# A change to a kernel

A Trainium2 kernel in raw Bass. Each change is traced through the code before it is run; then its result is given, and at the end why.

## The inputs

From the reference program:

~~~python
kernel_name = 'mk_conv_preact_d2_conv_nhwc192_42a537'
~~~

The reference program's inputs, by name, type and shape:

~~~text
x: float32 [4, 32, 32, 192]
L0_conv_W_in: float32 [192, 768]
L0_conv_conv_w: float32 [384, 1, 3, 3]
L0_conv_conv_b: float32 [384]
L0_conv_W_x: float32 [384, 44]
L0_conv_W_dt: float32 [12, 384]
L0_conv_b_dt: float32 [384]
L0_conv_A_log: float32 [384, 16]
L0_conv_D_param: float32 [384]
L0_conv_W_out: float32 [384, 192]
L0_conv_gamma: float32 [384]
L0_conv_beta: float32 [384]
L1_conv_W_in: float32 [192, 384]
L1_conv_b_in: float32 [384]
L1_conv_conv_w: float32 [384, 1, 3, 3]
L1_conv_ln_g: float32 [384]
L1_conv_ln_b: float32 [384]
L1_conv_W_out: float32 [384, 192]
L1_conv_b_out: float32 [192]
~~~

## The kernel

This version passes the check below. Parts that the changes do not touch are left out, as marked.

~~~python
from contextlib import ExitStack
import concourse.bass as bass
from concourse import mybir
F32 = mybir.dt.float32
I32 = mybir.dt.int32
ALU = mybir.AluOpType
ACT = mybir.ActivationFunctionType
AX = mybir.AxisListType
NB, HH, WW, DM = 4, 32, 32, 192
DI, NS, RK = 384, 16, 12
PX = HH * WW
NPOS = NB * PX
P = 128
CT = DI // P
MP, MT = 96, DM // 96
NX = 512
HP, WP = HH + 2, WW + 2
XD = RK + 2 * NS
GN_EPS, LN_EPS = 1e-5, 1e-5
DECAY, GAIN = 0.6, 0.4
TC = 32
NDIR = 4
SEG = NDIR * NB
# ... lines 24 to 32 left out
INNER = {"conv_w0": CT * 9, "conv_w1": CT * 9, "w_x": CT * XD, "a_log": CT * NS, "w_out0": CT * DM, "w_out1": CT * DM,
# ... lines 34 to 36 left out
def unpack(packed, columns):
    parts, at = {}, 0
    for name, n in columns.items():
        tiles = 1 if name in ("ident", "group_avg") else CT if columns is INNER else MT
# ... lines 41 to 67 left out
def group_norm(nc, t, name, src, dst):
    with ExitStack() as ctx:
        sem = lambda what: ctx.enter_context(nc.semaphore(f"{name}_{what}"))
        sb = lambda what, shape: ctx.enter_context(nc.sbuf_tensor(f"{name}_{what}", shape, F32))
        stats = sb("stats", [MP, MT, NB, PX // NX, 6])
        channel = sb("channel", [MP, MT, NB, 2])
# ... lines 74 to 77 left out
        stats_done, channel_done = sem("stats_done"), sem("channel_done")
        mean_ready, spread_step, var_ready = sem("mean_ready"), sem("spread_step"), sem("var_ready")
# ... lines 80 to 116 left out
def project_and_convolve(nc, t, name, xn, w_in, b_in, conv_w, conv_b, finish, dst):
    VEC, TEN = (0, 1), 2
    TAPS = [(i, j) for i in range(3) for j in range(3)]
    with ExitStack() as ctx:
        sem = lambda what: ctx.enter_context(nc.semaphore(f"{name}_{what}"))
        pad = [ctx.enter_context(nc.sbuf_tensor(f"{name}_pad{c}", [P, HP, WP], F32)) for c in range(CT)]
        diag = ctx.enter_context(nc.sbuf_tensor(f"{name}_diag", [P, len(TAPS), P], F32))
        proj = [ctx.enter_context(nc.psum_tensor(f"{name}_proj{c}", [P, HH, WW], F32)) for c in range(CT)]
        conv_ps = ctx.enter_context(nc.psum_tensor(f"{name}_conv", [P, HH, WW], F32))
# ... lines 126 to 129 left out
        conv_ready, finished = sem("conv_ready"), sem("finished")
# ... lines 131 to 139 left out
        def _(pe):
            for s in (*padded, finished):
                pe.sem_inc(s, 1)
            with pe.Fori(0, NB) as b:
                for c in (TEN, *VEC):
                    pe.wait_ge(padded[c], b + 1)
                    for h0, h1 in HALVES:
                        for k in range(MT):
                            last = pe.matmul(proj[c][:, h0:h1, :], w_in[:, k, c * P:(c + 1) * P],
# ... lines 149 to 153 left out
                for h0, h1 in HALVES:
                    for k, (i, j) in enumerate(TAPS):
                        last = pe.matmul(conv_ps[:, h0:h1, :], diag[:, k, :], pad[TEN][:, h0 + i:h1 + i, j:j + WW],
# ... lines 157 to 209 left out
def after(eng, semaphore, count):
    if not isinstance(count, int) or count > 0:
        eng.wait_ge(semaphore, count)
def selective_scans(nc, t, u, y):
    with ExitStack() as ctx:
        sem = lambda what: ctx.enter_context(nc.semaphore(f"ssm_{what}"))
        sb = lambda what, shape, dt=F32: ctx.enter_context(nc.sbuf_tensor(f"ssm_{what}", shape, dt))
# ... lines 217 to 227 left out
        gate = sb("gate", [P, CT, SEG, TC])
# ... lines 229 to 239 left out
        ps_bc = ctx.enter_context(nc.psum_tensor("ssm_ps_bc", [P, 2, 2, SEG, TC], F32))
        ps_x = ctx.enter_context(nc.psum_tensor("ssm_ps_x", [P, SEG * TC], F32))
# ... lines 242 to 249 left out
        tanh_done, gate_ready, gated = pair("tanh_done"), pair("gate_ready"), pair("gated")
# ... lines 251 to 257 left out
        def at_ends(v, k, forward, backward):
            whole = v[:, :, :, :]
            (parts, tile, seg) = whole.ap[0], whole.ap[1], whole.ap[2]
            tiles = [[tile[0], len(k)]] if len(k) > 1 else []
# ... lines 262 to 266 left out
        before = lambda c, n: c * (NS - 1) + n - 1
# ... lines 268 to 291 left out
        def _(pool):
# ... lines 293 to 304 left out
            def work(c):
                pool.wait_ge(dt_ready, c + 1)
                for r in range(NDIR):
                    pool.tensor_tensor(dtu[:, :, segs(r), :], dt[:, :, segs(r), 1:1 + TC], along(u, c, r), ALU.mult
                                       ).then_inc(dtu_ready, 1)
                settle(pool, dtu_ready, NDIR * c + NDIR)
                unit(c, 0, 0, c)
# ... lines 312 to 318 left out
        def _(act):
            act.activation(a_neg[:, :, :], t.a_log, ACT.Exp).then_inc(a_exp, 1)
            def unit(n, g, count):
                for k in range(CT):
                    if g:
                        act.wait_ge(scanned[1][k], 2 * count + 1)
                    act.activation(gate[:, k, :, :], cum[:, k, :, 1:1 + TC], ACT.Tanh, bias=t.half_log_guard[:, :],
                                   scale=a_half[:, k, bass.ds(n, 1)]).then_inc(tanh_done[g][k], 1)
# ... lines 327 to 329 left out
            def work(c):
                act.wait_ge(xdbl_ready, c + 1)
                act.activation(xd[:, :], ps_x[0:XD, :], ACT.Copy).then_inc(xd_copied, 1)
                for k in range(CT):
                    act.wait_ge(pre_ready, CT * c + k + 1)
                    act.activation(gate[:, k, :, :], ps_y[:, k, :, :], ACT.Abs, bias=t.b_dt[:, k:k + 1]).then_inc(abs_done, 1)
                act.wait_ge(abs_done, CT * c + CT)
                act.activation(gate[:, :, :, :], gate[:, :, :, :], ACT.Exp, scale=-1.0).then_inc(exp_done, 1)
                act.wait_ge(exp_done, c + 1)
                act.activation(dtu[:, :, :, :], gate[:, :, :, :], ACT.Ln, bias=1.0).then_inc(ln_done, 1)
                act.wait_ge(a_steps, 3)
                act.wait_ge(cum_ready, 2 * CT * c + 2 * CT)
                unit(0, 0, c)
# ... lines 343 to 348 left out
        def _(pe):
            for s in (*scanned[1], *summed[1], added):
                pe.sem_inc(s, 1)
            def spread(n, parity, g):
                for j in range(2):
                    row = RK + j * NS + n
                    last = pe.matmul(ps_bc[:, parity, j, :, :], t.ident[0:XD, row:row + 1].broadcast_to([XD, P]), xd[:, :],
# ... lines 356 to 362 left out
            def work(c):
                pe.wait_ge(added, NDIR * c + 1)
                for r in range(NDIR):
                    for k in range(CT):
                        last = pe.matmul(ps_x[0:XD, r * NB * TC:(r + 1) * NB * TC], t.w_x[:, k, :], along(u, c, r, k),
                                         start=(k == 0), stop=(k == CT - 1))
                last.then_inc(xdbl_ready, 1)
                pe.wait_ge(xd_copied, c + 1)
                for k in range(CT):
                    pe.matmul(ps_y[:, k, :, :], t.w_dt[:, k * P:(k + 1) * P], xd[0:RK, :], start=True, stop=True
                              ).then_inc(pre_ready, 1)
                spread(0, 0, 0)
                pe.wait_ge(setup, SETUP)
                pe.wait_ge(score_ready, c + 1)
                for j in range(2):
                    last = pe.matmul(ps_x[0:1, j * P:(j + 1) * P], score[:, j:j + 1], t.ident, start=True, stop=True)
                last.then_inc(score_rows, 1)
                add_up(0, c)
# ... lines 381 to 388 left out
        def _(dve):
# ... lines 390 to 412 left out
            def unit(n, parity, g, count):
                for k in range(CT):
# ... lines 415 to 417 left out
                    dve.tensor_tensor(drive[:, k, :, 1:1 + TC], gate[:, k, :, :], ps_bc[:, parity, 0, :, :], ALU.mult
# ... lines 419 to 424 left out
                    dve.tensor_tensor(hc[:, k, :, :], h[:, k, :, 1:1 + TC], ps_bc[:, parity, 1, :, :], ALU.mult
                                      ).then_inc(hc_ready[g][k], 1)
                    dve.tensor_copy(halves(carry[:, n, k, :]), at_ends(h, [k], *END)).then_inc(saved[g][k], 1)
            def work(c):
                for k in range(CT):
                    dve.wait_ge(abs_done, CT * c + k + 1)
                    dve.tensor_scalar(dt[:, k, :, 1:1 + TC], ps_y[:, k, :, :], t.b_dt[:, k:k + 1], 0.0, ALU.add, ALU.max
# ... lines 432 to 434 left out
                dve.tensor_scalar(drive[:, :, :, 1:1 + TC], gate[:, :, :, :], 1.0, -1.0, ALU.add, ALU.add).then_inc(dt_steps, 1)
                dve.wait_ge(dt_steps, 7 * c + 5)
                dve.tensor_tensor(drive[:, :, :, 1:1 + TC], gate[:, :, :, :], drive[:, :, :, 1:1 + TC], ALU.subtract).then_inc(dt_steps, 1)
                dve.wait_ge(ln_done, c + 1)
                dve.wait_ge(dt_steps, 7 * c + 6)
                dve.tensor_tensor(drive[:, :, :, 1:1 + TC], drive[:, :, :, 1:1 + TC], dtu[:, :, :, :], ALU.add).then_inc(dt_steps, 1)
                dve.wait_ge(dt_steps, 7 * c + 7)
                dve.tensor_tensor(dt[:, :, :, 1:1 + TC], dt[:, :, :, 1:1 + TC], drive[:, :, :, 1:1 + TC], ALU.add).then_inc(dt_ready, 1)
# ... lines 443 to 448 left out
                for j in range(2):
                    dve.tensor_tensor(slowest[:, j, :], a_slow[:, j, :], min_cum[:, :], ALU.mult).then_inc(score_steps, 1)
# ... lines 451 to 458 left out
            def rest(c):
                for k in range(CT):
                    settle(dve, summed[0][k], c + 1)
                states(dve, lambda n, parity: unit(n, parity, 1, before(c, n)))
                for k in range(CT):
                    dve.wait_ge(summed[1][k], before(c, NS) + 1)
                    dve.wait_ge(saved[1][k], before(c, NS))
                dve.memset(spare[:, 0:1], 0.0)
            def close(c):
# ... lines 468 to 470 left out
                    settle(dve, saved[0][k], c + 1)
                for place, r in enumerate(sorted(range(NDIR), key=lambda r: r not in BY_ROW)):
                    if place == NDIR // 2:
                        dve.wait_ge(added, NDIR * c + place + 1)
# ... lines 475 to 480 stand in the diff
    ROWS = HH // 2
    RING = 12
    SCAN_STEPS = 4 * CT + 2
    MIX_X = (1 + GAIN / 2) / (GAIN / 4 * (1 - DECAY ** 2))
    with ExitStack() as ctx:
        sem = lambda what: ctx.enter_context(nc.semaphore(f"t_{what}"))
        sb = lambda what, shape: ctx.enter_context(nc.sbuf_tensor(f"t_{what}", shape, F32))
        psum = lambda what, shape: ctx.enter_context(nc.psum_tensor(f"t_{what}", shape, F32))
        whole_u = u[:, :, :, :, :].rearrange("p b k h w -> p (b k h w)")
        x = whole_u[0:MP, 0:MT * NPOS].rearrange("p (k b n) -> p k b n", k=MT, b=NB)
        turned = whole_u[:, MT * NPOS:MT * NPOS + CT * PX].rearrange("p (k w h) -> p k w h", k=CT, w=WW)
        factor = whole_u[:, MT * NPOS + CT * PX:].rearrange("p (l i) -> p l i", i=WW)
        xz, xn = sb("xz", [MP, MT, PX]), sb("xn", [MP, MT, PX])
# ... lines 494 to 500 stand in the diff
        shift, spare = sb("shift", [MP, MT]), sb("spare", [1, 64])
        mean_ps, var_ps = psum("mean_ps", [P, NX]), psum("var_ps", [P, NX])
        out_ps = psum("out_ps", [MP, MT, NX])
        ring = psum("ring", [P, 2, NX])
        conv_ps = psum("conv_ps", [P, 2, ROWS, WW])
        group_ps = conv_ps[0:MP, 0, 0, 0:MT]
        borders, diags, factors, shift_product, shift_ready = (
            sem("borders"), sem("diags"), sem("factors"), sem("shift_product"), sem("shift_ready"))
        sum_y_done, mean_ready, centred, squared = sem("sum_y_done"), sem("mean_ready"), sem("centred"), sem("squared")
        sum_square_done, var_ready, log_done, rstd_ready = (
            sem("sum_square_done"), sem("var_ready"), sem("log_done"), sem("rstd_ready"))
        scaled, gated, projected, out_read = sem("scaled"), sem("gated"), sem("projected"), sem("out_read")
        xz_ready, ring_ready, ring_read = sem("xz_ready"), sem("ring_ready"), sem("ring_read")
        stats_done, channel_done, group_steps = sem("stats_done"), sem("channel_done"), sem("group_steps")
        group_mean_ready, group_var_ready, group_log, group_rstd_ready = (
            sem("group_mean_ready"), sem("group_var_ready"), sem("group_log"), sem("group_rstd_ready"))
        xn_ready = sem("xn_ready")
# ... lines 518 to 524 stand in the diff
        rows = lambda half: slice(half * ROWS, (half + 1) * ROWS)
        part = lambda b, half, k=slice(None): y[:, b, k, rows(half), :]
        line = lambda b, half, k: part(b, half, k).rearrange("p h w -> p (h w)")
# ... lines 528 to 530 left out
        def pad_item(i, c, half):
            return RING * i + 2 * CT + 2 * c + half
        def gate_n(i, half):
            return 4 * i - 2 + half if not isinstance(i, int) or i else half
        def final_n(i, half):
            return 4 * i + half if not isinstance(i, int) or i < NB else 4 * i - 2 + half
        places = iter(range(64))
        def free_place():
            place = next(places)
            return spare[:, place:place + 1]
# ... lines 541 to 546 stand in the diff
                sp.dma_start(x[:, :, b, :], d["x"].rearrange("(k p) (b n) -> p k b n", p=MP, b=NB)[:, :, b, :]
                             ).then_inc(sems.x_again[b], 16)
            for b in range(NB):
                sp.wait_ge(out_read, 2 * final_n(b + 1, 1) + 2)
                sp.dma_start(out.rearrange("(k p) (b n) -> p k b n", p=MP, b=NB)[:, :, b, :], x[:, :, b, :]
                             ).then_inc(sems.out_done, 16)
            sp.wait_ge(sems.out_done, 16 * NB)
# ... lines 554 to 596 stand in the diff
                act.activation(square[:, :, :], lines(b, half), ACT.Square).then_inc(squared, 1)
            def reciprocal_std(n):
                act.wait_ge(var_ready, n + 1)
                after(act, scaled, CT * n)
                act.activation(rstd[:, :], var_ps[:, :], ACT.Ln, bias=eps).then_inc(log_done, 1)
                act.wait_ge(log_done, n + 1)
                act.activation(rstd[:, :], rstd[:, :], ACT.Exp, scale=-0.5).then_inc(rstd_ready, 1)
            def silu_z(i, half):
                for c in range(CT):
                    j = z_item(0, half, c)
                    act.wait_ge(ring_ready, z_item(i, half, c) + 1)
                    after(act, gated, CT * (2 * i + half - 1) + c + 1)
                    act.activation(gate[:, c, :], ring[:, j % 2, :], ACT.Silu).then_inc(ring_read, 1)
            def group_rstds(i):
                act.wait_ge(group_var_ready, i + 1)
                act.activation(spread[:, :], group_ps, ACT.Ln, bias=t.gn_eps[0:MP, :]).then_inc(group_log, 1)
                act.wait_ge(group_log, i + 1)
                act.activation(group_rstd[:, :], spread[:, :], ACT.Exp, scale=-0.5).then_inc(group_rstd_ready, 1)
            def pad_image(i):
                for c in range(CT):
                    for half in range(2):
                        j = pad_item(0, c, half)
                        act.wait_ge(ring_ready, pad_item(i, c, half) + 1)
                        if c == TEN:
                            after(act, conv_ready, 2 * i)
                        else:
                            after(act, taps_done[c], len(TAPS) * i)
                        act.activation(pad[c][:, 1 + half * ROWS:1 + (half + 1) * ROWS, 1:1 + WW],
                                       ring[:, j % 2, :].rearrange("p (h w) -> p h w", w=WW), ACT.Identity,
                                       bias=t.b_in1[:, c:c + 1]).then_inc(ring_read, 1)
            def finish_conv(i, half):
                act.wait_ge(conv_ready, 2 * i + half + 1)
                after(act, ema_steps[1], (2 * CT + 1) * i - CT - 1)
                act.activation(y[:, i, TEN, rows(half), :], conv_ps[:, half, :, :], ACT.Copy).then_inc(conv_read, 1)
                act.activation(turned[:, TEN, :, rows(half)].rearrange("p w h -> p h w"), conv_ps[:, half, :, :], ACT.Copy
                               ).then_inc(conv_read, 1)
            def turn(i, c):
                act.wait_ge(taps_done[c], len(TAPS) * (i + 1))
                after(act, ema_steps[1], (2 * CT + 1) * i - CT - 1)
                carry_waits_act()
                act.activation(turned[:, c, :, :].rearrange("p w h -> p h w"), y[:, i, c, :, :], ACT.Copy
                               ).then_inc(turned_ready, 1)
            def gate_part(i):
# ... lines 640 to 658 stand in the diff
                finish_conv(0, half)
            for c in VEC:
# ... lines 661 to 682 stand in the diff
                        last = pe.matmul(ring[:, j % 2, :], t.w_in0[:, k, DI + c * P:DI + (c + 1) * P], xz[:, k, cols(half)],
                                         start=(k == 0), stop=(k == MT - 1))
                    last.then_inc(ring_ready, 1)
            def project(b, half, n, w):
                after(pe, out_read, 2 * n)
                for m in range(MT):
                    for k in range(CT):
                        last = pe.matmul(out_ps[:, m, :], w[:, k, m * MP:(m + 1) * MP], part(b, half, k),
                                         start=(k == 0), stop=(k == CT - 1))
                last.then_inc(projected, 1)
            def project_gate(i, half):
                pe.wait_ge(gated, CT * (2 * i + half + 1))
                project(i, half, gate_n(i, half), t.w_out0)
            def project_final(b, half, n):
                pe.wait_ge(scaled, CT * (n + 1))
                project(b, half, n, t.w_out1)
            def group_sums(i):
                pe.wait_ge(channel_done, MT * (i + 1))
                after(pe, conv_read, 4 * i)
# ... lines 702 to 737 stand in the diff
                                     start=(k == 0), stop=(k == CT - 1))
# ... lines 739 to 762 stand in the diff
        def _(dve):
            def normalise_for_z(b):
                after(dve, ring_ready, RING * (b - 1) + 2 * CT)
                for k in range(MT):
                    dve.tensor_scalar(xz[:, k, :], x[:, k, b, :], t.gn_mean[:, k, bass.ds(b, 1)], t.gn_rstd[:, k, bass.ds(b, 1)],
                                      ALU.subtract, ALU.mult).then_inc(xz_ready, 1)
            def centre(b, half, n):
                dve.wait_ge(mean_ready, n + 1)
                dve.tensor_tensor(lines(b, half), lines(b, half), mean_ps[:, None, :].broadcast_to([P, CT, NX]), ALU.subtract
                                  ).then_inc(centred, 1)
            def scale(b, half, n, gamma):
                dve.wait_ge(rstd_ready, n + 1)
                for k in range(CT):
                    here = line(b, half, k)
                    dve.scalar_tensor_tensor(here, here, gamma[:, k:k + 1], rstd[:, :], ALU.mult, ALU.mult).then_inc(scaled, 1)
            def apply_gate(i, half):
                for k in range(CT):
                    here = line(i, half, k)
                    dve.wait_ge(ring_read, z_item(i, half, k) + 1)
                    dve.wait_ge(scaled, CT * gate_n(i, half) + k + 1)
                    dve.scalar_tensor_tensor(here, here, t.beta0[:, k:k + 1], gate[:, k, :], ALU.add, ALU.mult).then_inc(gated, 1)
            def residual_gate(i, half):
                dve.wait_ge(projected, gate_n(i, half) + 1)
                here = x[:, :, i, cols(half)]
                dve.tensor_tensor(here, out_ps[:, :, :], here, ALU.add).then_inc(out_read, 2)
            def residual_final(b, half, n):
                dve.wait_ge(projected, n + 1)
# ... lines 790 to 805 stand in the diff
                dve.wait_ge(group_steps, 4 * i + 1)
                dve.tensor_tensor(spread[:, :], channel[:, :, 0], group_mean[:, :], ALU.subtract).then_inc(group_steps, 1)
                dve.wait_ge(group_steps, 4 * i + 2)
                dve.tensor_tensor(spread[:, :], spread[:, :], spread[:, :], ALU.mult).then_inc(group_steps, 1)
                dve.wait_ge(group_steps, 4 * i + 3)
                dve.tensor_tensor(spread[:, :], spread[:, :], channel[:, :, 1], ALU.add).then_inc(group_steps, 1)
            def normalise_for_local(i):
                dve.wait_ge(group_rstd_ready, i + 1)
                after(dve, ring_ready, RING * i)
# ... lines 815 to 823 stand in the diff
                        dve.scalar_tensor_tensor(here, window, t.conv_w1[:, c, k:k + 1], here, ALU.mult, ALU.add
                                                 ).then_inc(taps_done[c], 1)
                    else:
                        dve.tensor_scalar(here, window, t.conv_w1[:, c, k:k + 1], None, ALU.mult).then_inc(taps_done[c], 1)
            zeros_first = factor.rearrange("p l i -> p (l i)")
            def ema_forward(b, axis):
                if axis == 0:
                    dve.wait_ge(conv_read, 4 * (b + 1))
                    for c in VEC:
# ... lines 833 to 839 stand in the diff
                                           source.rearrange("p l i -> p (l i)"), 0.0, ALU.mult, ALU.add).then_inc(ema_steps[axis], 1)
            def ema_backward(b, axis):
                done = (2 * CT + 1) * b + CT
                dve.wait_ge(ema_steps[axis], done)
                last = ema[axis][:, :, :, WW - 1]
                dve.tensor_scalar(last, last, 1 / (1 - DECAY ** 2), None, ALU.mult).then_inc(ema_steps[axis], 1)
                dve.wait_ge(ema_steps[axis], done + 1)
                for k in range(CT):
                    line_back = ema[axis][:, k, :, :].rearrange("p l i -> p (l i)")[:, ::-1]
                    dve.tensor_tensor_scan(line_back, zeros_first, line_back, 0.0, ALU.mult, ALU.add).then_inc(ema_steps[axis], 1)
            def mix_rows(b):
# ... lines 851 to 879 stand in the diff
            dve.wait_ge(factors, 2)
# ... lines 881 to 913 stand in the diff
                scale(last, half, n + half, t.gamma1)
            for half in range(2):
                residual_final(last, half, n + half)
def build(nc, d, out):
    with ExitStack() as ctx:
        sb = lambda name, shape, dt=F32: ctx.enter_context(nc.sbuf_tensor(name, shape, dt))
        sem = lambda name: ctx.enter_context(nc.semaphore(name))
        sems = Names()
        sems.x_in = [sem(f"x_in{b}") for b in range(NB)]
        sems.x_again = [sem(f"x_again{b}") for b in range(NB)]
        sems.params, sems.fills, sems.out_done = sem("params"), sem("fills"), sem("out_done")
# ... lines 925 to 935 left out
        t.gamma0, t.beta0, t.gamma1, t.beta1 = inner["gamma0"], inner["beta0"], inner["gamma1"], inner["beta1"]
        t.w_in0, t.w_in1, t.b_out1, t.group_avg = model["w_in0"], model["w_in1"], model["b_out1"], model["group_avg"]
# ... lines 938 to 940 left out
def stages(nc, t, sems, d, out, u, y):
    with nc.sbuf_tensor("xn0", [MP, MT, NB, PX], F32) as xn:
        t.x = xn
        load(nc, t, sems, d)
        group_norm(nc, t, "gn0", xn, xn)
        project_and_convolve(nc, t, "conv0", xn, t.w_in0, None, t.conv_w0, t.conv_b0, ACT.Silu, u)
    selective_scans(nc, t, u, y)
    gate_mix_and_project(nc, t, sems, d, out, y, u)
_SOURCES = {"conv_w0": "L0_conv_conv_w", "conv_w1": "L1_conv_conv_w", "w_x": "L0_conv_W_x", "a_log": "L0_conv_A_log",
            "w_out0": "L0_conv_W_out", "w_out1": "L1_conv_W_out", "conv_b0": "L0_conv_conv_b", "b_dt": "L0_conv_b_dt",
            "d_skip": "L0_conv_D_param", "gamma0": "L0_conv_gamma", "beta0": "L0_conv_beta", "b_in1": "L1_conv_b_in",
            "gamma1": "L1_conv_ln_g", "beta1": "L1_conv_ln_b", "w_in0": "L0_conv_W_in", "w_in1": "L1_conv_W_in",
            "b_out1": "L1_conv_b_out"}
def kernel(**inputs):
# ... lines 955 to 960 left out
    def pack(columns, rows):
# ... lines 962 to 964 left out
        return np.ascontiguousarray(np.concatenate(parts, axis=1))
# ... lines 966 to 975 left out
~~~

## The check

Each version is built for the chip and then run in the instruction-level simulator with its race detector on. The run must end, and the outputs must be finite and agree with the reference within bounds. A version can fail by a data race, a semaphore race, a deadlock, NaN or inf, wrong values, a read of memory that it has not written, or a refusal by the build. The simulator fills memory that was never written with NaN and refuses most reads of bytes that still belong to an earlier tile.

## Change 1, to the kernel above

~~~diff
--- before.py
+++ after.py
@@ -475,6 +475,7 @@
                         dve.memset(spare[:, 0:1], 0.0)
                     dve.tensor_tensor(along(y, c, r), ps_y[:, :, segs(r), :], along(y, c, r), ALU.add).then_inc(added, 1)
             chunks(dve, work, rest, close)
+EXP_AND_LN = 6
 def gate_mix_and_project(nc, t, sems, d, out, y, u):
     VEC, TEN = (0, 1), 2
     TAPS = [(i, j) for i in range(3) for j in range(3)]
@@ -494,7 +495,7 @@
         pad = [sb(f"pad{c}", [P, HP, WP]) for c in range(CT)]
         diag = sb("diag", [P, len(TAPS), P])
         square, gate = sb("square", [P, CT, NX]), sb("gate", [P, CT, NX])
-        sum_y, sum_square, rstd = sb("sum_y", [P, NX]), sb("sum_square", [P, NX]), sb("rstd", [P, NX])
+        sum_y, sum_square, rstd = sb("sum_y", [P, 2, NX]), sb("sum_square", [P, NX]), sb("rstd", [P, NX])
         ema = [sb("ema_w", [P, CT, HH, WW]), sb("ema_h", [P, CT, WW, HH])]
         stats, channel = sb("stats", [MP, MT, 2, 6]), sb("channel", [MP, MT, 2])
         group_mean, spread, group_rstd = sb("group_mean", [MP, MT]), sb("spread", [MP, MT]), sb("group_rstd", [MP, MT])
@@ -518,7 +519,7 @@
         taps_done = [sem(f"taps_done{c}") for c in VEC]
         conv_ready, conv_read, turned_ready = sem("conv_ready"), sem("conv_read"), sem("turned_ready")
         ema_steps = [sem("ema_w_steps"), sem("ema_h_steps")]
-        mixed, mixed_h = sem("mixed"), sem("mixed_h")
+        mixed_rows, mixed_columns = sem("mixed_rows"), [sem(f"mixed_columns{k}") for k in range(CT)]
         block = ctx.enter_context(nc.Block())
         avg, eps = t.avg_inner[:, :], t.gn_eps[:, :]
         cols = lambda half: slice(half * NX, (half + 1) * NX)
@@ -541,6 +542,13 @@
         carry_waits_pool = lambda: nc.gpsimd.tensor_tensor(free_place(), t.ident[0:1, 0:1], t.ident[0:1, 0:1], ALU.mult)
         carry_waits_act = lambda: nc.scalar.activation(free_place(), t.ident[0:1, 0:1], ACT.Copy)
         carry_waits_dve = lambda: nc.vector.memset(free_place(), 0.0)
+        def mix_columns(eng, b, k):
+            eng.wait_ge(mixed_rows, b + 1)
+            eng.wait_ge(ema_steps[1], (2 * CT + 1) * (b + 1))
+            if eng is nc.gpsimd:
+                carry_waits_pool()
+            eng.tensor_tensor(y[:, b, k, :, :], y[:, b, k, :, :], ema[1][:, k, :, :].rearrange("p w h -> p h w"), ALU.add
+                              ).then_inc(mixed_columns[k], 1)
         @block.sync
         def _(sp):
             for b in range(NB):
@@ -554,43 +562,51 @@
         @block.gpsimd
         def _(pool):
             def sums_of_tiles(b, half, n):
-                after(pool, mean_ready, n)
+                after(pool, mean_ready, n - 1)
                 carry_waits_pool()
-                pool.tensor_tensor(sum_y[:, :], line(b, half, 0), line(b, half, 1), ALU.add).then_inc(sum_y_done, 1)
+                here = sum_y[:, half, :]
+                pool.tensor_tensor(here, line(b, half, 0), line(b, half, 1), ALU.add).then_inc(sum_y_done, 1)
                 pool.wait_ge(sum_y_done, 2 * n + 1)
                 carry_waits_pool()
-                pool.tensor_tensor(sum_y[:, :], sum_y[:, :], line(b, half, 2), ALU.add).then_inc(sum_y_done, 1)
+                pool.tensor_tensor(here, here, line(b, half, 2), ALU.add).then_inc(sum_y_done, 1)
             def sums_of_squares(n):
                 pool.wait_ge(squared, n + 1)
                 after(pool, var_ready, n)
                 pool.tensor_tensor(sum_square[:, :], square[:, 0, :], square[:, 1, :], ALU.add).then_inc(sum_square_done, 1)
                 pool.wait_ge(sum_square_done, 2 * n + 1)
                 pool.tensor_tensor(sum_square[:, :], sum_square[:, :], square[:, 2, :], ALU.add).then_inc(sum_square_done, 1)
-            def norm(b, number):
-                for half in range(2):
-                    sums_of_tiles(b, half, number(half))
-                for half in range(2):
-                    sums_of_squares(number(half))
-            def mix_columns(b):
-                pool.wait_ge(mixed, b + 1)
-                pool.wait_ge(ema_steps[1], (2 * CT + 1) * (b + 1))
-                for k in range(CT):
-                    pool.tensor_tensor(y[:, b, k, :, :], y[:, b, k, :, :], ema[1][:, k, :, :].rearrange("p w h -> p h w"), ALU.add
-                                       ).then_inc(mixed_h, 1)
-                pool.wait_ge(mixed_h, CT * (b + 1))
             for c in range(CT):
                 pool.memset(pad[c][:, :, :], 0.0).then_inc(borders, 1)
-            norm(0, lambda half: gate_n(0, half))
+            for half in range(2):
+                sums_of_tiles(0, half, gate_n(0, half))
+            for half in range(2):
+                sums_of_squares(gate_n(0, half))
             for k in range(len(TAPS)):
                 pool.tensor_scalar(diag[:, k, :], t.ident, t.conv_w1[:, TEN, k:k + 1], 1.0, ALU.mult, ALU.mult).then_inc(diags, 1)
             with pool.Fori(1, NB) as i:
-                norm(i, lambda half: gate_n(i, half))
-                mix_columns(i - 1)
-                norm(i - 1, lambda half: final_n(i, half))
-            mix_columns(NB - 1)
-            norm(NB - 1, lambda half: final_n(NB, half))
+                for half in range(2):
+                    sums_of_tiles(i, half, gate_n(i, half))
+                for half in range(2):
+                    sums_of_squares(gate_n(i, half))
+                mix_columns(pool, i - 1, TEN)
+                for c in VEC:
+                    pool.wait_ge(mixed_columns[c], i)
+                pool.wait_ge(mixed_columns[TEN], i)
+                for half in range(2):
+                    sums_of_tiles(i - 1, half, final_n(i, half))
+                for half in range(2):
+                    sums_of_squares(final_n(i, half))
+            mix_columns(pool, NB - 1, TEN)
+            for c in range(CT):
+                pool.wait_ge(mixed_columns[c], NB)
+            for half in range(2):
+                sums_of_tiles(NB - 1, half, final_n(NB, half))
+            for half in range(2):
+                sums_of_squares(final_n(NB, half))
         @block.scalar
         def _(act):
+            def load_exp_ln():
+                act.add_instruction(mybir.InstLoadActFuncSet(name=nc.get_next_instruction_name(), act_func_set_id=EXP_AND_LN))
             def squares(b, half, n):
                 act.wait_ge(centred, n + 1)
                 after(act, sum_square_done, 2 * n)
@@ -640,19 +656,12 @@
                 squares(i, 0, gate_n(i, 0))
                 silu_z(i, 0)
                 squares(i, 1, gate_n(i, 1))
-                reciprocal_std(gate_n(i, 0))
                 silu_z(i, 1)
-                reciprocal_std(gate_n(i, 1))
+                load_exp_ln()
+                for half in range(2):
+                    reciprocal_std(gate_n(i, half))
                 group_rstds(i)
                 pad_image(i)
-            def final_part(b, number, fill=(lambda: None,) * 4):
-                squares(b, 0, number(0))
-                fill[0]()
-                reciprocal_std(number(0))
-                squares(b, 1, number(1))
-                fill[1]()
-                reciprocal_std(number(1))
-                fill[2]()
             act.wait_ge(borders, CT)
             gate_part(0)
             for half in range(2):
@@ -661,22 +670,32 @@
                 turn(0, c)
             with act.Fori(1, NB) as i:
                 gate_part(i)
-                final_part(i - 1, lambda half: final_n(i, half),
-                           (lambda: finish_conv(i, 0), lambda: finish_conv(i, 1), lambda: [turn(i, c) for c in VEC]))
-            final_part(NB - 1, lambda half: final_n(NB, half), (lambda: None,) * 3)
+                squares(i - 1, 0, final_n(i, 0))
+                squares(i - 1, 1, final_n(i, 1))
+                reciprocal_std(final_n(i, 0))
+                finish_conv(i, 0)
+                reciprocal_std(final_n(i, 1))
+                turn(i, 0)
+                finish_conv(i, 1)
+                turn(i, 1)
+            n = final_n(NB, 0)
+            squares(NB - 1, 0, n)
+            squares(NB - 1, 1, n + 1)
+            reciprocal_std(n)
+            reciprocal_std(n + 1)
         @block.tensor
         def _(pe):
-            def mean(n):
+            def mean(n, half):
                 pe.wait_ge(sum_y_done, 2 * n + 2)
                 after(pe, centred, n)
-                pe.matmul(mean_ps[:, :], avg, sum_y[:, :], start=True, stop=True).then_inc(mean_ready, 1)
+                pe.matmul(mean_ps[:, :], avg, sum_y[:, half, :], start=True, stop=True).then_inc(mean_ready, 1)
             def variance(n):
                 pe.wait_ge(sum_square_done, 2 * n + 2)
                 after(pe, log_done, n)
                 pe.matmul(var_ps[:, :], avg, sum_square[:, :], start=True, stop=True).then_inc(var_ready, 1)
-            def z(i, half):
+            def z(i, half, tiles):
                 pe.wait_ge(xz_ready, MT * (i + 1))
-                for c in range(CT):
+                for c in tiles:
                     j = z_item(0, half, c)
                     after(pe, ring_read, z_item(i, half, c) - 1)
                     for k in range(MT):
@@ -702,36 +721,41 @@
                 pe.matmul(group_ps, t.group_avg, channel[:, :, 0], start=True, stop=True).then_inc(group_mean_ready, 1)
                 pe.wait_ge(group_steps, 4 * i + 4)
                 pe.matmul(group_ps, t.group_avg, spread[:, :], start=True, stop=True).then_inc(group_var_ready, 1)
-            def project_local(i):
+            def project_local(i, c):
                 pe.wait_ge(xn_ready, MT * (i + 1))
-                for c in range(CT):
-                    for half in range(2):
-                        j = pad_item(0, c, half)
-                        pe.wait_ge(ring_read, pad_item(i, c, half) - 1)
-                        for k in range(MT):
-                            last = pe.matmul(ring[:, j % 2, :], t.w_in1[:, k, c * P:(c + 1) * P], xn[:, k, cols(half)],
-                                             start=(k == 0), stop=(k == MT - 1))
-                        last.then_inc(ring_ready, 1)
-            def convolve(i, half):
-                pe.wait_ge(ring_read, pad_item(i, TEN, 1) + 1)
-                pe.wait_ge(group_log, i + 1)
-                after(pe, conv_read, 4 * i)
-                for k, (di, dj) in enumerate(TAPS):
+                for half in range(2):
+                    j = pad_item(0, c, half)
+                    pe.wait_ge(ring_read, pad_item(i, c, half) - 1)
+                    for k in range(MT):
+                        last = pe.matmul(ring[:, j % 2, :], t.w_in1[:, k, c * P:(c + 1) * P], xn[:, k, cols(half)],
+                                         start=(k == 0), stop=(k == MT - 1))
+                    last.then_inc(ring_ready, 1)
+            def convolve(i, half, taps):
+                if taps.start == 0:
+                    pe.wait_ge(ring_read, pad_item(i, TEN, 1) + 1)
+                    pe.wait_ge(group_log, i + 1)
+                    after(pe, conv_read, 4 * i)
+                for k in taps:
+                    di, dj = TAPS[k]
                     last = pe.matmul(conv_ps[:, half, :, :], diag[:, k, :],
                                      pad[TEN][:, half * ROWS + di:(half + 1) * ROWS + di, dj:dj + WW],
                                      start=(k == 0), stop=(k == len(TAPS) - 1))
-                last.then_inc(conv_ready, 1)
+                if taps.stop == len(TAPS):
+                    last.then_inc(conv_ready, 1)
             def gate_part(i):
-                mean(gate_n(i, 0))
-                z(i, 0)
-                mean(gate_n(i, 1))
+                mean(gate_n(i, 0), 0)
+                z(i, 0, (0, 1))
+                mean(gate_n(i, 1), 1)
+                z(i, 0, (2,))
+                z(i, 1, (0, 1))
                 variance(gate_n(i, 0))
-                z(i, 1)
+                z(i, 1, (2,))
                 variance(gate_n(i, 1))
                 for half in range(2):
                     project_gate(i, half)
                 group_sums(i)
-                project_local(i)
+                for c in VEC:
+                    project_local(i, c)
             for m in range(MT):
                 for k in range(CT):
                     last = pe.matmul(out_ps[:, m, 0:1], t.w_out1[:, k, m * MP:(m + 1) * MP], t.beta1[:, k:k + 1],
@@ -739,24 +763,30 @@
             last.then_inc(shift_product, 1)
             pe.wait_ge(shift_ready, 1)
             gate_part(0)
+            project_local(0, TEN)
             pe.wait_ge(diags, len(TAPS))
             for half in range(2):
-                convolve(0, half)
+                convolve(0, half, range(0, 9))
             with pe.Fori(1, NB) as i:
                 gate_part(i)
-                mean(final_n(i, 0))
-                convolve(i, 0)
+                mean(final_n(i, 0), 0)
+                project_local(i, TEN)
+                mean(final_n(i, 1), 1)
+                convolve(i, 0, range(0, 3))
                 variance(final_n(i, 0))
-                mean(final_n(i, 1))
-                convolve(i, 1)
+                convolve(i, 0, range(3, 7))
                 variance(final_n(i, 1))
-                for half in range(2):
-                    project_final(i - 1, half, final_n(i, half))
+                convolve(i, 0, range(7, 9))
+                convolve(i, 1, range(0, 2))
+                project_final(i - 1, 0, final_n(i, 0))
+                convolve(i, 1, range(2, 6))
+                project_final(i - 1, 1, final_n(i, 1))
+                convolve(i, 1, range(6, 9))
             n = final_n(NB, 0)
-            mean(n)
-            mean(n + 1)
-            variance(n)
-            variance(n + 1)
+            for half in range(2):
+                mean(n + half, half)
+            for half in range(2):
+                variance(n + half)
             for half in range(2):
                 project_final(NB - 1, half, n + half)
         @block.vector
@@ -790,16 +820,16 @@
                 for m in range(MT):
                     here = x[:, m, b, cols(half)]
                     dve.scalar_tensor_tensor(here, out_ps[:, m, :], shift[:, m:m + 1], here, ALU.add, ALU.add).then_inc(out_read, 1)
-            def group_statistics(i):
-                for half in range(2):
-                    dve.wait_ge(out_read, 2 * gate_n(i, half) + 2)
+            def channel_statistics(i, half):
+                dve.wait_ge(out_read, 2 * gate_n(i, half) + 2)
+                carry_waits_dve()
+                for k in range(MT):
+                    dve.bn_stats(stats[:, k, half, :], x[:, k, i, cols(half)]).then_inc(stats_done, 1)
+                if half:
+                    dve.wait_ge(stats_done, 2 * MT * (i + 1))
                     carry_waits_dve()
                     for k in range(MT):
-                        dve.bn_stats(stats[:, k, half, :], x[:, k, i, cols(half)]).then_inc(stats_done, 1)
-                dve.wait_ge(stats_done, 2 * MT * (i + 1))
-                carry_waits_dve()
-                for k in range(MT):
-                    dve.bn_aggr(channel[:, k, :], stats[:, k, :, :]).then_inc(channel_done, 1)
+                        dve.bn_aggr(channel[:, k, :], stats[:, k, :, :]).then_inc(channel_done, 1)
             def group_spread(i):
                 dve.wait_ge(group_mean_ready, i + 1)
                 dve.tensor_copy(group_mean[:, :], group_ps).then_inc(group_steps, 1)
@@ -815,9 +845,11 @@
                 for k in range(MT):
                     dve.tensor_scalar(xn[:, k, :], x[:, k, i, :], group_mean[:, k:k + 1], group_rstd[:, k:k + 1],
                                       ALU.subtract, ALU.mult).then_inc(xn_ready, 1)
-            def convolve(i, c):
-                dve.wait_ge(ring_read, pad_item(i, c, 1) + 1)
-                for k, (di, dj) in enumerate(TAPS):
+            def convolve(i, c, taps):
+                if taps.start == 0:
+                    dve.wait_ge(ring_read, pad_item(i, c, 1) + 1)
+                for k in taps:
+                    di, dj = TAPS[k]
                     window, here = pad[c][:, di:di + HH, dj:dj + WW], y[:, i, c, :, :]
                     if k:
                         dve.wait_ge(taps_done[c], len(TAPS) * i + k)
@@ -833,7 +865,8 @@
                         dve.wait_ge(taps_done[c], len(TAPS) * (b + 1))
                 else:
                     dve.wait_ge(turned_ready, len(VEC) * (b + 1))
-                    after(dve, mixed_h, CT * b)
+                    for k in range(CT):
+                        after(dve, mixed_columns[k], b)
                 for k in range(CT):
                     source = y[:, b, k, :, :] if axis == 0 else turned[:, k, :, :]
                     dve.tensor_tensor_scan(ema[axis][:, k, :, :].rearrange("p l i -> p (l i)"), zeros_first,
@@ -851,29 +884,42 @@
                 dve.wait_ge(ema_steps[0], (2 * CT + 1) * (b + 1))
                 here = y[:, b, :, :, :].rearrange("p k h w -> p (k h w)")
                 dve.scalar_tensor_tensor(here, here, MIX_X, ema[0][:, :, :, :].rearrange("p k h w -> p (k h w)"), ALU.mult, ALU.add
-                                         ).then_inc(mixed, 1)
-            def step(i, ema_parts, final_parts):
+                                         ).then_inc(mixed_rows, 1)
+            def turn(i, b):
+                def before(work, *args):
+                    if b is not None:
+                        work(b, *args)
                 normalise_for_z(i)
                 centre(i, 0, gate_n(i, 0))
-                ema_parts[0]()
+                before(ema_forward, 0)
                 centre(i, 1, gate_n(i, 1))
-                ema_parts[1]()
-                scale(i, 0, gate_n(i, 0), t.gamma0)
-                apply_gate(i, 0)
-                ema_parts[2]()
-                scale(i, 1, gate_n(i, 1), t.gamma0)
-                apply_gate(i, 1)
+                before(ema_forward, 1)
+                before(ema_backward, 1)
+                for half in range(2):
+                    scale(i, half, gate_n(i, half), t.gamma0)
+                    apply_gate(i, half)
+                before(ema_backward, 0)
                 residual_gate(i, 0)
-                ema_parts[3]()
+                channel_statistics(i, 0)
+                before(mix_rows)
                 residual_gate(i, 1)
-                group_statistics(i)
+                channel_statistics(i, 1)
                 group_spread(i)
+                before(lambda b: mix_columns(dve, b, 0))
                 normalise_for_local(i)
-                final_parts[0]()
-                convolve(i, 0)
-                final_parts[1]()
-                convolve(i, 1)
-                final_parts[2]()
+                before(lambda b: mix_columns(dve, b, 1))
+                convolve(i, 0, range(0, 4))
+                before(centre, 0, final_n(i, 0))
+                convolve(i, 0, range(4, 7))
+                before(centre, 1, final_n(i, 1))
+                convolve(i, 0, range(7, 9))
+                convolve(i, 1, range(0, 3))
+                before(scale, 0, final_n(i, 0), t.gamma1)
+                convolve(i, 1, range(3, 6))
+                before(scale, 1, final_n(i, 1), t.gamma1)
+                convolve(i, 1, range(6, 9))
+                for half in range(2):
+                    before(residual_final, half, final_n(i, half))
             dve.memset(factor, DECAY).then_inc(factors, 1)
             dve.wait_ge(factors, 1)
             dve.memset(factor[:, :, 0], 0.0).then_inc(factors, 1)
@@ -881,33 +927,20 @@
             dve.wait_ge(shift_product, 1)
             dve.tensor_tensor(shift[:, :], out_ps[:, :, 0], t.b_out1, ALU.add).then_inc(shift_ready, 1)
             dve.wait_ge(shift_ready, 1)
-            nothing = [lambda: None] * 4
             dve.wait_ge(sems.x_again[0], 16)
-            step(0, nothing, nothing)
+            turn(0, None)
             for b in range(1, NB):
                 dve.wait_ge(sems.x_again[b], 16)
             with dve.Fori(1, NB) as i:
-                b = i - 1
-                def final_first():
-                    centre(b, 0, final_n(i, 0))
-                def final_second():
-                    scale(b, 0, final_n(i, 0), t.gamma1)
-                    centre(b, 1, final_n(i, 1))
-                def final_last():
-                    scale(b, 1, final_n(i, 1), t.gamma1)
-                    for half in range(2):
-                        residual_final(b, half, final_n(i, half))
-                def ema_last():
-                    ema_backward(b, 0)
-                    mix_rows(b)
-                step(i, [lambda: ema_forward(b, 0), lambda: ema_forward(b, 1), lambda: ema_backward(b, 1), ema_last],
-                     [final_first, final_second, final_last])
+                turn(i, i - 1)
             last, n = NB - 1, final_n(NB, 0)
-            for axis in range(2):
-                ema_forward(last, axis)
-            for axis in (1, 0):
-                ema_backward(last, axis)
+            ema_forward(last, 0)
+            ema_forward(last, 1)
+            ema_backward(last, 0)
+            ema_backward(last, 1)
             mix_rows(last)
+            for c in VEC:
+                mix_columns(dve, last, c)
             for half in range(2):
                 centre(last, half, n + half)
             for half in range(2):
~~~

### Trace

1. The diff, hunk by hunk.
 - A constant `EXP_AND_LN = 6` is added.
 - `sum_y` becomes `[P, 2, NX]`, which is 2 KiB more per partition.
 - `mixed` and `mixed_h` become `mixed_rows` and three `mixed_columns[k]`.
 - `mix_columns(eng, b, k)` is added. Pool takes tile 2 and the vector queue takes tiles 0 and 1, on `y` and `ema[1]`.
 - Pool: `sums_of_tiles` picks `sum_y[:, half, :]` and waits `mean_ready` at n - 1. `norm` is unrolled.
 - Scalar: `load_exp_ln` is added. `gate_part` moves both `reciprocal_std` calls behind `silu_z(i, 1)`. `final_part` is unrolled in a new order.
 - Tensor: `mean(n, half)`, `z` by tiles, `project_local` by tile and `convolve` by taps, all re-interleaved over `ring`, `conv_ps`, `mean_ps`, `var_ps` and `out_ps`.
 - Vector: statistics by half, `convolve` by taps, `ema_forward` waiting on three semaphores, `step` replaced by `turn`, and a new tail.

2. Does the two-slot `sum_y` get overwritten early? `gate_n` gives 0, 1 for image 0, then 4i-2 and 4i-1. `final_n` gives 4i and 4i+1, then 14 and 15 at the tail. Parity therefore equals `half` throughout. The writer of number n last shared its slot with n-2, and `after(pool, mean_ready, n - 1)` asks that mean n-2 has completed. For n = 0 and 1 the count is not positive and no wait is emitted. For n = 2 it is 1, so mean 0 is done. For n = 15 it is 14, so mean 13 is done. `pe.wait_ge(sum_y_done, 2 * n + 2)` guards the reader. Closed by those two waits.

3. Do the split mix semaphores agree? `mixed_columns[k]` rises once per image, whichever queue issues it. Pool waits for all three at `i` before summing image i-1, and at `NB` in the tail. `mix_columns` itself waits `mixed_rows` at b+1 and `ema_steps[1]` at 7(b+1), which covers forward 3, border 1 and backward 3. The next `ema_forward(b, 1)` waits for each of the three at b before rewriting `ema[1]`. The counts agree for b = 0, 1 and 3.

4. Next comes the scalar order in `gate_part(0)`. After the change it runs `squares(0, 0, 0)`, `silu_z(0, 0)`, `squares(0, 1, 1)`, `silu_z(0, 1)`, `load_exp_ln()`, then `reciprocal_std(0)` and `reciprocal_std(1)`. The removed order had `reciprocal_std(gate_n(i, 0))` between `squares(i, 1, ...)` and `silu_z(i, 1)`. The question is whether `silu_z(0, 1)` needs anything that `reciprocal_std(0)` gives.

5. `silu_z` has `after(act, gated, CT * (2 * i + half - 1) + c + 1)` before it writes `gate[:, c, :]`. With i = 0, half = 0 the counts are -2, -1 and 0, and `after` emits no wait. With i = 0, half = 1 they are 1, 2 and 3, all positive, so a wait is emitted. `gate` is still `[P, CT, NX]` with no slot for the half, and the hunk that widens `sum_y` leaves it so.

6. Who raises `gated` to 1? The printed increment is in `apply_gate`, whose first trip is `apply_gate(0, 0)` on the vector queue. It waits `scaled` at `CT * gate_n(0, 0) + 0 + 1` = 1. `scaled` is raised by `scale(0, 0, 0, t.gamma0)`, which waits `rstd_ready` at 1. `rstd_ready` is raised only by the Exp in `reciprocal_std`.
 That first call stands on the scalar queue behind `silu_z(0, 1)`. The Trainium skill's PSUM page says the ScalarE queue is strict FIFO, so the later activation cannot overtake one whose wait is unmet.
 The cycle is: the scalar queue waits for `gated` >= 1, vector waits for `rstd_ready` >= 1, and that increment is later on the scalar queue.

7. Could another increment release it? A seed of `gated` would disagree with its other use: `project_gate` waits `CT * (2 * i + half + 1)`, 3 for the first half, exactly what `apply_gate(0, 0)` yields from zero. For i = 1, half = 0 the scalar wait is 3 + c + 1, exactly tile c of `apply_gate(0, 1)`. Both formulas count from zero. In the old order `reciprocal_std(0)` preceded `silu_z(0, 1)`, so the chain could move. In the new order nothing printed breaks the cycle.

8. Does the run reach that point? Mean 0 needs `sum_y_done` 2, which Pool supplies. `z(0, 0, (0, 1))` and then tile 2 fill the ring as `ring_read` is raised by `silu_z(0, 0)`, which has no `gated` wait. `centre` of both halves needs only the two means, and in `turn(0, None)` both precede `scale`. Both `squares` then run. `z(0, 1, (0, 1))` needs reads of earlier ring items only, so `ring_ready` arrives for half 1. `variance(0)` follows once the sums of squares exist. Scalar stands at the `gated` wait and vector at `rstd_ready`.

9. The remaining places, briefly. `load_exp_ln` adds an instruction with no tensor operands; the printed lines show neither its constructor nor the meaning of set 6, and the Trainium skill does not give the id, so no refusal can be derived. Semaphores grow by two. The tap splits in `convolve` keep `start` on k = 0 and the increment on tap 8; `conv_ps[:, half]` receives no other group between its slices. In the tail, `ema_backward(last, 0)` before `(last, 1)` uses separate buffers and counters. Nothing here fails ahead of step 6.

10. Weighing: the cycle of step 6 is certain on every schedule and lies in image 0, before any loop. No race or value fault was found ahead of it. The forecast is that the kernel stops with the scalar queue at `gated` >= 1 and the vector queue at `rstd_ready` >= 1.

Verdict before the run: it deadlocks (chance of passing: 3 in 100).

### Result

The version deadlocked.

~~~text
DeadlockException: Deadlock detected!
simulate(): machine quiescent with 17 timeline(s) still parked — deadlock:
  Core 0: DVE waits for ACT, ACT waits for DVE.
  The program has branches, so an instruction said to be still to come may never run.
  Core 0: DVE is stuck at I-2490 (TensorScalarPtr, kernel.py:807): t_rstd_ready (Sem213) is 0 and must be >= 1. ACT I-1786 (Activation, kernel.py:619) would add 1, but comes 7 instructions after I-1775, where ACT is stuck; 7 more instructions would add to it.
  Core 0: ACT is stuck at I-1775 (Activation, kernel.py:625): t_gated (Sem215) is 0 and must be >= 1. DVE I-2495 (TensorScalarPtr, kernel.py:813) would add 1, but comes 4 instructions after I-2490, where DVE is stuck; 11 more instructions would add to it.
  Core 0: PL is stuck at I-1638 (EventSemaphore, just before kernel.py:575): t_squared (Sem209) is 2 and must
~~~

## Trying a fix

Step 6 found this cycle: DVE's `rstd_ready` is 0 with 1 required at I-2490, and ACT's `gated` is 0 with 1 required at I-1775. Two slots in `gate` let both SiLU halves precede the norms; Pool's line is cut after `t_squared` 2.

~~~diff
--- before.py
+++ after.py
@@ -495,5 +495,5 @@
         pad = [sb(f"pad{c}", [P, HP, WP]) for c in range(CT)]
         diag = sb("diag", [P, len(TAPS), P])
-        square, gate = sb("square", [P, CT, NX]), sb("gate", [P, CT, NX])
+        square, gate = sb("square", [P, CT, NX]), sb("gate", [P, 2, CT, NX])
         sum_y, sum_square, rstd = sb("sum_y", [P, 2, NX]), sb("sum_square", [P, NX]), sb("rstd", [P, NX])
         ema = [sb("ema_w", [P, CT, HH, WW]), sb("ema_h", [P, CT, WW, HH])]
@@ -622,6 +622,6 @@
                     j = z_item(0, half, c)
                     act.wait_ge(ring_ready, z_item(i, half, c) + 1)
-                    after(act, gated, CT * (2 * i + half - 1) + c + 1)
-                    act.activation(gate[:, c, :], ring[:, j % 2, :], ACT.Silu).then_inc(ring_read, 1)
+                    after(act, gated, CT * (2 * i + half - 2) + c + 1)
+                    act.activation(gate[:, half, c, :], ring[:, j % 2, :], ACT.Silu).then_inc(ring_read, 1)
             def group_rstds(i):
                 act.wait_ge(group_var_ready, i + 1)
@@ -811,5 +811,5 @@
                     dve.wait_ge(ring_read, z_item(i, half, k) + 1)
                     dve.wait_ge(scaled, CT * gate_n(i, half) + k + 1)
-                    dve.scalar_tensor_tensor(here, here, t.beta0[:, k:k + 1], gate[:, k, :], ALU.add, ALU.mult).then_inc(gated, 1)
+                    dve.scalar_tensor_tensor(here, here, t.beta0[:, k:k + 1], gate[:, half, k, :], ALU.add, ALU.mult).then_inc(gated, 1)
             def residual_gate(i, half):
                 dve.wait_ge(projected, gate_n(i, half) + 1)
~~~

For image 0 every new `gated` count is at most 0, so ACT reaches `reciprocal_std`. In the loop, the count for half 0 of image 1 is c + 1, exactly the earlier read of that slot. The slot adds 6 KiB per partition; a recount of the visible buffers leaves room, though left-out allocations are uncertain. The later queue orders were followed without another cycle. A race or value fault hidden by the deadlock remains possible. Chance of passing: 82 in 100.

The patched version passed the check.

The run confirms that both SiLU halves now go ahead and that the re-interleaved queue orders complete in the simulator; the patched version was not run on a chip. It cures the fault: the change's order stays, and each write of a `gate` slot still waits for that slot's last read. It gives up 6 KiB per partition. The room left rests on left-out allocations, which the build accepted; no other printed place needs mending.

## Why change 1 failed

The deciding rule is the skill's strict FIFO for the ScalarE and VectorE queues, together with the code's own waits: an increment that stands behind an unmet wait on the same queue cannot release it.

The same `gated` wait stood in the starting kernel. There `reciprocal_std(gate_n(i, 0))` came before `silu_z(i, 1)`, so the wait could be met. The wait protected the single slot; the order only kept the increments that it needs ahead of it.

A chip would hang too; the skill's page on hangs lists unsatisfiable semaphore waits. Not run there.

The trace in hindsight. The forecast was right, by the real cause. Steps 5 and 6 decided it, and the message also settles step 7's doubt about a seed, since `gated` still reads 0.

Step 1 is false in "moves both `reciprocal_std` calls behind `silu_z(i, 1)`": the second call already stood behind it, so only the first crossed it.

Step 8's ring order rested on `z_item`, whose definition is left out; the ACT stop at `gated` bears out that ACT got there. Step 9 left the table-set id 6 open; the patched version leaves it unchanged and passed in the simulator, which says nothing of a chip.

To carry over. When a producer call is moved behind another call on the same in-order queue, evaluate the moved-over call's waits for the first trip and for a later one, and follow each increment back, to see whether it needs the call just moved.
